# A change to a kernel

A Trainium2 kernel in raw Bass. Each change is traced through the code before it is run; then its result is given, and at the end why.

## The inputs

From the reference program:

~~~python
kernel_name = 'mk_dlrm_tower_d1_rec_r8_82cdd1'
~~~

The reference program's inputs, by name, type and shape:

~~~text
r_dense_x: float32 [2048, 128]
ids: int32 [2048, 26]
tbl_0: float32 [1250, 128]
tbl_1: float32 [1250, 128]
tbl_2: float32 [1250, 128]
tbl_3: float32 [12500, 128]
tbl_4: float32 [1250, 128]
tbl_5: float32 [12500, 128]
tbl_6: float32 [1000, 128]
tbl_7: float32 [125000, 128]
tbl_8: float32 [12500, 128]
tbl_9: float32 [12500, 128]
tbl_10: float32 [12500, 128]
tbl_11: float32 [1000, 128]
tbl_12: float32 [1000, 128]
tbl_13: float32 [1250, 128]
tbl_14: float32 [1000, 128]
tbl_15: float32 [1000, 128]
tbl_16: float32 [12500, 128]
tbl_17: float32 [1000, 128]
tbl_18: float32 [12500, 128]
tbl_19: float32 [12500, 128]
tbl_20: float32 [1250, 128]
tbl_21: float32 [1000, 128]
tbl_22: float32 [1250, 128]
tbl_23: float32 [1250, 128]
tbl_24: float32 [1000, 128]
tbl_25: float32 [1000, 128]
W_top1: float32 [479, 512]
b_top1: float32 [512]
W_top2: float32 [512, 256]
b_top2: float32 [256]
W_top3: float32 [256, 1]
~~~

## The kernel

This version passes the check below.

~~~python
from contextlib import ExitStack
import concourse.bass as bass
import numpy as np
from concourse import mybir
B, D, F = 2048, 128, 27
SIZES = [1250, 1250, 1250, 12500, 1250, 12500, 1000, 125000, 12500, 12500, 12500, 1000, 1000,
         1250, 1000, 1000, 12500, 1000, 12500, 12500, 1250, 1000, 1250, 1250, 1000, 1000]
P = 128
NB, TL, Q, G = 8, 2, 4, 32
C = B // NB
ROWS, CH = 125, 8
NT = 8
RESIDENT = [f for f in range(26) if SIZES[f] == ROWS * CH][:NT]
GATHERED = [f for f in range(26) if f not in RESIDENT]
NG = len(GATHERED)
ORDER = RESIDENT + GATHERED + [26]
FP = 32
H1, H2 = 512, 256
PAIRS = F * (F - 1) // 2
ZI, ZD = 9, 13
ZROWS = ZI * ZD
ZC = PAIRS // ZROWS
def pair_rows():
    flat = [28 * i + d for i in range(F - 1) for d in range(1, ZD + 1)]
    flat += [28 * i + 14 for i in range(PAIRS - len(flat))]
    return flat
def w1_order():
    def row(a, b):
        a, b = min(a, b), max(a, b)
        return a * (F - 1) - a * (a - 1) // 2 + b - a - 1
    rows = [row(ORDER[r // F], ORDER[r % F]) for r in pair_rows()]
    return np.array(rows + list(range(PAIRS, PAIRS + D)))
def build(nc, dense, row_ids, col_ids, tables, w1, b1, w2, b2, w3, y):
    fp32, f32r, i32 = mybir.dt.float32, mybir.dt.float32r, mybir.dt.int32
    ALU, ACT = mybir.AluOpType, mybir.ActivationFunctionType
    scratch = nc.dram_tensor("scratch", (F * F, C), fp32, kind="Internal").ap()
    row_ids_v = row_ids.rearrange("(b q t g) f -> b t g q f", b=NB, q=Q, t=TL)
    dense_v = dense.rearrange("(b q t g) d -> b t g q d", b=NB, q=Q, t=TL)
    with ExitStack() as ctx:
        def sb(name, shape, dt=fp32):
            return ctx.enter_context(nc.sbuf_tensor(name, shape, dt))
        def ps(name, shape, dt=fp32):
            return ctx.enter_context(nc.psum_tensor(name, shape, dt))
        def sem(name):
            return ctx.enter_context(nc.semaphore(name))
        ident = sb("ident", [P, P])
        rowid = sb("rowid", [P, CH])
        ids_all = sb("ids_all", [P, NB, TL, NG], i32)
        idx = sb("idx", [P, TL, NG], i32)
        idb = sb("idb", [P, NT, C], i32)
        stage = sb("stage", [P, 2, CH * D])
        tab_hi = sb("tab_hi", [P, NT, CH, D], f32r)
        tab_lo = sb("tab_lo", [P, NT, CH, D], f32r)
        onehot = sb("onehot", [P, CH, C], f32r)
        rows = sb("rows", [P, TL, NG + 1, D])
        et = sb("et", [P, TL, P, FP])
        zc = sb("zc", [P, F, TL * G])
        z = sb("z", [P, ZC, C])
        z_hi, z_lo = (sb(n, [P, ZC, C], f32r) for n in ("z_hi", "z_lo"))
        dense_hi, dense_lo = (sb(n, [P, C], f32r) for n in ("dense_hi", "dense_lo"))
        w1_hi, w1_lo = (sb(n, [P, ZC + 1, H1], f32r) for n in ("w1_hi", "w1_lo"))
        w2_hi, w2_lo = (sb(n, [P, H1 // P, H2], f32r) for n in ("w2_hi", "w2_lo"))
        w2_stage = sb("w2_stage", [P, H1 // P, H2])
        w3s = sb("w3s", [P, H2 // P])
        b1s = sb("b1s", [P, H1 // P])
        b2s = sb("b2s", [P, H2 // P])
        h1 = sb("h1", [P, H1 // P, C])
        h1_hi, h1_lo = (sb(n, [P, H1 // P, C], f32r) for n in ("h1_hi", "h1_lo"))
        h2 = sb("h2", [P, H2 // P, C])
        ys = sb("ys", [1, C])
        ring_t = [ps(f"ring_t{i}", [P, 512]) for i in range(2)]
        ring_m = [ps(f"ring_m{i}", [P, 512]) for i in range(2)]
        ring_g = [ps(f"ring_g{i}", [P, 8, P]) for i in range(2)]
        l1_bank = [ring_g[1][:, 4 * k:4 * k + 4, :].rearrange("p a c -> p (a c)") for k in range(2)]
        l2_bank, l3_bank = ring_m[1][:, :], ring_m[0][0:1, :]
        def feature(t, slot, n=1):
            return et[:, t, :, slot:slot + n].rearrange("d s f -> d f s")
        memset_done = sem("memset_done")
        consts_ready = sem("consts_ready")
        pad_ready = sem("pad_ready")
        ids0_loaded = sem("ids0_loaded")
        ids_loaded = sem("ids_loaded")
        idx_ready = sem("idx_ready")
        idb_loaded = sem("idb_loaded")
        dense_loaded = [sem(f"dense_loaded{t}") for t in range(TL)]
        gathered = [sem(f"gathered{t}") for t in range(TL)]
        table_loaded = [sem(f"table_loaded{i}") for i in range(2)]
        tiles_begun = sem("tiles_begun")
        weights_loaded = sem("weights_loaded")
        hi_ready = sem("hi_ready")
        lo_ready = sem("lo_ready")
        onehot_ready = sem("onehot_ready")
        onehot_used = sem("onehot_used")
        picked_copied = sem("picked_copied")
        t_full, t_free = sem("t_full"), sem("t_free")
        g_full, g_act, g_dve = sem("g_full"), sem("g_act"), sem("g_dve")
        dense_hi_ready, dense_lo_ready = sem("dense_hi_ready"), sem("dense_lo_ready")
        z_hi_ready, z_lo_ready = sem("z_hi_ready"), sem("z_lo_ready")
        h1_hi_ready, h1_lo_ready = sem("h1_hi_ready"), sem("h1_lo_ready")
        w2_loaded = sem("w2_loaded")
        scratch_written = sem("scratch_written")
        z_loaded = sem("z_loaded")
        l1_full, h1_ready = sem("l1_full"), sem("h1_ready")
        l2_full, h2_ready = sem("l2_full"), sem("h2_ready")
        l3_full, y_ready = sem("l3_full"), sem("y_ready")
        y_stored = sem("y_stored")
        PAIR = NT // 2
        TU = (NG + 1 + 3) // 4
        GU = G // 8
        ZDMA = 4
        STEPS = NT
        T_STEP = 2
        L1_STEP = 4
        def transposed(b, t):
            return (b * TL + t + 1) * TU
        def picked_before_mlp_ends(b):
            return NB * PAIR if isinstance(b, int) and b == NB - 1 else (b + 2) * PAIR
        def g_use(b, t, u):
            return b * (TL * GU) + t * GU + u
        def early(n, depth):
            return isinstance(n, int) and n < depth
        def turns0(b, j):
            first = 5 if early(b, 1) else T_STEP
            return range(TU)[2 * (j - first):2 * (j - first) + 2] if j >= first else []
        def turns1(u):
            return range(TU)[2 * (u - 1):2 * (u - 1) + 2] if u >= 1 else []
        block = ctx.enter_context(nc.Block())
        @block.sync
        def _(sp):
            def load_dense(b, t):
                sp.dma_start(rows[:, t, NG, :], dense_v[b, t]).then_inc(dense_loaded[t], 16)
            def load_idb(b):
                sp.dma_start(idb[:, :, :], col_ids[:, bass.ds(b * C, C)].partition_broadcast(P)).then_inc(idb_loaded, 16)
            def load_table(j):
                if j >= 2:
                    sp.wait_ge(hi_ready, j - 1)
                    sp.wait_ge(lo_ready, j - 1)
                src = tables[RESIDENT[j]].rearrange("(p c) d -> p (c d)", c=CH)
                for rows_ in (slice(0, 112), slice(112, ROWS)):
                    sp.dma_start(stage[rows_, j % 2, :], src[rows_]).then_inc(table_loaded[j % 2], 16)
            for t in range(TL):
                sp.dma_start(ids_all[:, 0, t, :], row_ids_v[0, t]).then_inc(ids0_loaded, 16)
            load_table(0)
            load_idb(0)
            for j in range(1, NT):
                load_table(j)
            for t in range(TL):
                load_dense(0, t)
            with sp.Fori(1, NB) as b:
                for t in range(TL):
                    sp.dma_start(ids_all[:, b, t, :], row_ids_v[b, t]).then_inc(ids_loaded, 16)
            for k in range(ZC + 1):
                if k % 2 == 0:
                    sp.wait_ge(hi_ready, NT - 1 + k // 2)
                    sp.wait_ge(lo_ready, NT - 1 + k // 2)
                n = ZROWS if k < ZC else D
                sp.dma_start(stage[0:n, k // 2, (k % 2) * H1:(k % 2 + 1) * H1],
                             w1[k * ZROWS:k * ZROWS + n]).then_inc(table_loaded[k // 2], 16)
            sp.dma_start(w2_stage[:, :, :], w2.rearrange("(k p) n -> p k n", p=P)).then_inc(w2_loaded, 16)
            sp.dma_start(w3s[:, :], w3).then_inc(weights_loaded, 16)
            sp.dma_start(b1s[:, :], b1).then_inc(weights_loaded, 16)
            sp.dma_start(b2s[:, :], b2).then_inc(weights_loaded, 16)
            def store_y(b):
                sp.wait_ge(y_ready, b + 1)
                sp.dma_start(y[bass.ds(b * C, C), :].rearrange("s o -> o s"), ys[:, :]).then_inc(y_stored, 16)
            def exchange(b):
                sp.wait_ge(g_act, (b + 1) * TL * GU)
                sp.wait_ge(g_dve, (b + 1) * TL * GU)
                if not early(b, 1):
                    sp.wait_ge(z_loaded, b * ZDMA * 16)
                for q in range(Q):
                    sp.dma_start(scratch.rearrange("(i j) c -> i j c", j=F)[:, :, q * TL * G:(q + 1) * TL * G],
                                 zc[32 * q:32 * q + F, :, :]).then_inc(scratch_written, 16)
                sp.wait_ge(scratch_written, (b + 1) * Q * 16)
                if not early(b, 1):
                    sp.wait_ge(z_lo_ready, b)
                base = scratch[0:1, :].offset
                for k in range(ZC):
                    n = min(ZI, F - 1 - ZI * k)
                    src = bass.AP(scratch.tensor, base + (28 * ZI * k + 1) * C, [[28 * C, n], [C, ZD], [1, C]])
                    sp.dma_start(z[0:n * ZD, k, :], src).then_inc(z_loaded, 16)
                src = bass.AP(scratch.tensor, base + 14 * C, [[28 * C, ZD], [1, C]])
                sp.dma_start(z[ZROWS - ZD:ZROWS, ZC - 1, :], src).then_inc(z_loaded, 16)
            def next_inputs(b):
                sp.wait_ge(onehot_ready, b * NT * CH)
                load_idb(b)
                for t in range(TL):
                    sp.wait_ge(t_full, transposed(b - 1, t))
                    load_dense(b, t)
            next_inputs(1)
            exchange(0)
            with sp.Fori(1, NB - 1) as b:
                next_inputs(b + 1)
                exchange(b)
                store_y(b - 1)
            exchange(NB - 1)
            store_y(NB - 2)
            store_y(NB - 1)
            sp.wait_ge(y_stored, NB * 16)
        @block.gpsimd
        def _(pool):
            def gather(t, indices):
                for k, f in enumerate(GATHERED):
                    pool.indirect_dma_start(
                        out=rows[:, t, k, :], out_offset=None, in_=tables[f],
                        in_offset=bass.IndirectOffsetOnAxis(ap=indices[:, k:k + 1], axis=0),
                    ).then_inc(gathered[t], 16)
            pool.memset(ident[:, :], 0.0).then_inc(memset_done, 1)
            pool.iota(rowid[:, :], pattern=[[1, CH]], base=0, channel_multiplier=CH,
                      allow_small_or_imprecise_dtypes=True).then_inc(consts_ready, 1)
            pool.wait_ge(memset_done, 1)
            pool.affine_select(out=ident[:, :], in_=ident[:, :], compare_op=ALU.not_equal, fill=1.0,
                               base=0, pattern=[[-1, P]], channel_multiplier=1).then_inc(consts_ready, 1)
            pool.wait_ge(ids0_loaded, TL * 16)
            for t in range(TL):
                gather(t, ids_all[:, 0, t, :])
            pool.wait_ge(ids_loaded, (NB - 1) * TL * 16)
            with pool.Fori(1, NB) as b:
                for t in range(TL):
                    pool.wait_ge(gathered[t], b * NG * 16)
                    pool.wait_ge(t_full, transposed(b - 1, t))
                    pool.tensor_copy(idx[:, t, :], ids_all[:, b, t, :]).then_inc(idx_ready, 1)
                    pool.wait_ge(idx_ready, (b - 1) * TL + t + 1)
                    pool.sem_inc(tiles_begun, 1)
                    gather(t, idx[:, t, :])
        @block.tensor
        def _(pe):
            def pick_rows(b, j):
                if j % 2 == 0 and not early(b * PAIR + j // 2, 2):
                    pe.wait_ge(picked_copied, b * PAIR + j // 2 - 1)
                if j == 0 and not early(b, 2):
                    pe.wait_ge(y_ready, b - 1)
                if early(b, 1):
                    pe.wait_ge(hi_ready, j + 1)
                    pe.wait_ge(lo_ready, j + 1)
                out = ring_m[(j // 2) % 2][:, (j % 2) * C:(j % 2 + 1) * C]
                for c in range(CH):
                    pe.wait_ge(onehot_ready, (b * NT + j) * CH + c + 1)
                    nc.tensor.matmul(out, tab_hi[0:ROWS, j, c, :], onehot[0:ROWS, c, :], start=(c == 0), stop=False)
                    nc.tensor.matmul(out, tab_lo[0:ROWS, j, c, :], onehot[0:ROWS, c, :],
                                     start=False, stop=(c == CH - 1)).then_inc(onehot_used, 1)
            def transpose_rows(b, t, u):
                if u == 0:
                    pe.wait_ge(gathered[t], (b + 1) * NG * 16)
                    pe.wait_ge(dense_loaded[t], (b + 1) * 16)
                n = (b * TL + t) * TU + u
                if not early(n, 2):
                    pe.wait_ge(t_free, n - 1)
                for f in range(4 * u, min(4 * u + 4, NG + 1)):
                    last = nc.tensor.transpose(ring_t[(t * TU + u) % 2][:, (f % 4) * P:(f % 4 + 1) * P],
                                               rows[:, t, f, :], ident[:, :])
                last.then_inc(t_full, 1)
            def products(b, t):
                pe.wait_ge(t_free, transposed(b, t))
                pe.wait_ge(picked_copied, (b + 1) * PAIR)
                for u in range(GU):
                    if t == 0:
                        for v in turns1(u):
                            transpose_rows(b, 1, v)
                    n = g_use(b, t, u)
                    if not early(n, 2):
                        pe.wait_ge(g_act, n - 1)
                        pe.wait_ge(g_dve, n - 1)
                    if t == 0 and not early(b, 1):
                        if u == 1:
                            layer2(b - 1)
                        if u == 2:
                            layer3(b - 1)
                    for k in range(8):
                        four = et[:, t, (8 * u + k) * Q:(8 * u + k + 1) * Q, :]
                        last = nc.tensor.matmul(ring_g[u % 2][:, k, 0:Q * F], four.rearrange("d s f -> d (s f)"),
                                                four[:, :, 0:F], start=True, stop=True)
                    last.then_inc(g_full, 1)
            def times(out, w_hi, w_lo, x_hi, x_lo, start, stop):
                nc.tensor.matmul(out, w_hi, x_lo, start=start, stop=False)
                nc.tensor.matmul(out, w_lo, x_hi, start=False, stop=False)
                return nc.tensor.matmul(out, w_hi, x_hi, start=False, stop=stop)
            def layer1(b, o):
                if o == 0:
                    pe.wait_ge(z_lo_ready, b + 1)
                    pe.wait_ge(dense_lo_ready, (b + 1) * TL)
                    pe.wait_ge(g_act, (b + 1) * TL * GU)
                    pe.wait_ge(g_dve, (b + 1) * TL * GU)
                out, cols = l1_bank[o // 2][:, (o % 2) * C:(o % 2 + 1) * C], slice(o * P, (o + 1) * P)
                for i in range(ZC + 1):
                    n = ZROWS if i < ZC else D
                    x_hi, x_lo = (z_hi[0:n, i, :], z_lo[0:n, i, :]) if i < ZC else (dense_hi[:, :], dense_lo[:, :])
                    last = times(out, w1_hi[0:n, i, cols], w1_lo[0:n, i, cols], x_hi, x_lo, i == 0, i == ZC)
                if o % 2 == 1:
                    last.then_inc(l1_full, 1)
            def layer2(b):
                pe.wait_ge(h1_lo_ready, (b + 1) * 2)
                pe.wait_ge(picked_copied, picked_before_mlp_ends(b))
                for o in range(H2 // P):
                    for i in range(H1 // P):
                        cols = slice(o * P, (o + 1) * P)
                        last = times(l2_bank[:, o * C:(o + 1) * C], w2_hi[:, i, cols], w2_lo[:, i, cols],
                                     h1_hi[:, i, :], h1_lo[:, i, :], i == 0, i == H1 // P - 1)
                last.then_inc(l2_full, 1)
            def layer3(b):
                pe.wait_ge(h2_ready, b + 1)
                for i in range(H2 // P):
                    last = nc.tensor.matmul(l3_bank[:, 0:C], w3s[:, i:i + 1], h2[:, i, :],
                                            start=(i == 0), stop=(i == H2 // P - 1))
                last.then_inc(l3_full, 1)
            pe.wait_ge(pad_ready, 1)
            pe.wait_ge(consts_ready, 2)
            def one_block(b):
                for j in range(STEPS):
                    for u in turns0(b, j):
                        transpose_rows(b, 0, u)
                    pick_rows(b, j)
                    if j >= L1_STEP and not early(b, 1):
                        layer1(b - 1, j - L1_STEP)
                for t in range(TL):
                    products(b, t)
            one_block(0)
            pe.wait_ge(weights_loaded, 3 * 16)
            pe.wait_ge(lo_ready, NT + 3)
            with pe.Fori(1, NB) as b:
                one_block(b)
            for o in range(H1 // P):
                layer1(NB - 1, o)
            layer2(NB - 1)
            layer3(NB - 1)
        @block.scalar
        def _(act):
            def copy_picked(b, jj):
                act.wait_ge(onehot_used, (b * NT + 2 * jj + 2) * CH)
                src = ring_m[jj % 2][:, :].rearrange("d (h q t g) -> d h q t g", h=2, q=Q, t=TL)
                for t in range(TL):
                    out = et[:, t, :, 2 * jj:2 * jj + 2].rearrange("d (g q) f -> d f q g", q=Q)
                    last = nc.scalar.copy(out, src[:, :, :, t, :])
                last.then_inc(picked_copied, 1)
            def copy_transposed(b, t, u):
                act.wait_ge(t_full, (b * TL + t) * TU + u + 1)
                nf = min(4, NG + 1 - 4 * u)
                nc.scalar.copy(feature(t, NT + 4 * u, nf),
                               ring_t[(t * TU + u) % 2][:, 0:nf * P].rearrange("d (f s) -> d f s", f=nf)).then_inc(t_free, 1)
            def copy_products(b, t):
                if t == 0 and not early(b, 1):
                    act.wait_ge(scratch_written, b * Q * 16)
                for u in range(GU):
                    if t == 0:
                        for v in turns1(u):
                            copy_transposed(b, 1, v)
                    if t == 0 and not early(b, 1):
                        if u == 1:
                            relu2(b - 1)
                        if u == 2:
                            copy_y(b - 1)
                    act.wait_ge(g_full, g_use(b, t, u) + 1)
                    for q in (0, 1):
                        last = nc.scalar.copy(
                            zc[32 * q:32 * q + F, :, t * G + 8 * u:t * G + 8 * u + 8].rearrange("i j s -> i s j"),
                            ring_g[u % 2][32 * q:32 * q + F, :, F * q:F * (q + 1)])
                    last.then_inc(g_act, 1)
            def relu1(b, k):
                act.wait_ge(l1_full, b * 2 + k + 1)
                if k == 0 and not early(b, 1):
                    act.wait_ge(h1_lo_ready, b * 2)
                for o in (2 * k, 2 * k + 1):
                    last = nc.scalar.activation(h1[:, o, :], l1_bank[k][:, (o % 2) * C:(o % 2 + 1) * C], ACT.Relu,
                                                bias=b1s[:, o:o + 1])
                last.then_inc(h1_ready, 1)
            def relu2(b):
                act.wait_ge(l2_full, b + 1)
                for o in range(H2 // P):
                    last = nc.scalar.activation(h2[:, o, :], l2_bank[:, o * C:(o + 1) * C], ACT.Relu, bias=b2s[:, o:o + 1])
                last.then_inc(h2_ready, 1)
            def copy_y(b):
                act.wait_ge(l3_full, b + 1)
                if not early(b, 1):
                    act.wait_ge(y_stored, b * 16)
                nc.scalar.copy(ys[0:1, :], l3_bank[:, 0:C]).then_inc(y_ready, 1)
            def step(b, j):
                for u in turns0(b, j):
                    copy_transposed(b, 0, u)
                if j % 2 == 1:
                    copy_picked(b, j // 2)
                if j in (L1_STEP + 1, L1_STEP + 3) and not early(b, 1):
                    relu1(b - 1, (j - L1_STEP) // 2)
            for j in range(NT):
                act.wait_ge(table_loaded[j % 2], 32 * (j // 2 + 1))
                nc.scalar.copy(tab_hi[0:ROWS, j, :, :].rearrange("p c d -> p (c d)"), stage[0:ROWS, j % 2, :]).then_inc(hi_ready, 1)
                if j >= 1:
                    step(0, j - 1)
            step(0, NT - 1)
            for t in range(TL):
                copy_products(0, t)
            for k in range(2):
                act.wait_ge(table_loaded[k], 32 * (NT // 2 + 1))
                for c in (2 * k, 2 * k + 1):
                    n = ZROWS if c < ZC else D
                    last = nc.scalar.copy(w1_hi[0:n, c, :], stage[0:n, k, (c % 2) * H1:(c % 2 + 1) * H1])
                last.then_inc(hi_ready, 1)
            act.wait_ge(w2_loaded, 16)
            nc.scalar.copy(w2_hi[:, :, :], w2_stage[:, :, :]).then_inc(hi_ready, 1)
            act.wait_ge(weights_loaded, 3 * 16)
            with act.Fori(1, NB) as b:
                for j in range(STEPS):
                    step(b, j)
                for t in range(TL):
                    copy_products(b, t)
            for k in range(2):
                relu1(NB - 1, k)
            relu2(NB - 1)
            copy_y(NB - 1)
        @block.vector
        def _(dve):
            def compare(b, j, chunks=range(CH)):
                if j == 0 and chunks[0] == 0:
                    dve.wait_ge(idb_loaded, (b + 1) * 16)
                for c in chunks:
                    n = (b * NT + j) * CH + c
                    if not early(n, CH):
                        dve.wait_ge(onehot_used, n - CH + 1)
                    nc.vector.tensor_scalar(onehot[0:ROWS, c, :], idb[0:ROWS, j, :],
                                            rowid[0:ROWS, c:c + 1], None, ALU.is_equal).then_inc(onehot_ready, 1)
            def split_dense(b, t):
                dve.wait_ge(t_free, transposed(b, t))
                if t == 0 and not early(b, 1):
                    dve.wait_ge(l1_full, b * 2)
                src = et[:, t, :, F - 1].rearrange("d (g q) -> d q g", q=Q)
                hi, lo = (x[:, :].rearrange("d (q t g) -> d q t g", q=Q, t=TL)[:, :, t, :] for x in (dense_hi, dense_lo))
                nc.vector.tensor_copy(hi, src).then_inc(dense_hi_ready, 1)
                dve.wait_ge(dense_hi_ready, b * TL + t + 1)
                nc.vector.tensor_tensor(lo, src, hi.bitcast(fp32), ALU.subtract).then_inc(dense_lo_ready, 1)
            def split_z(b):
                dve.wait_ge(z_loaded, (b + 1) * ZDMA * 16)
                if not early(b, 1):
                    dve.wait_ge(l1_full, b * 2)
                src, hi, lo = (x[0:ZROWS, :, :].rearrange("p k c -> p (k c)") for x in (z, z_hi, z_lo))
                nc.vector.tensor_copy(hi, src).then_inc(z_hi_ready, 1)
                dve.wait_ge(z_hi_ready, b + 1)
                nc.vector.tensor_tensor(lo, src, hi.bitcast(fp32), ALU.subtract).then_inc(z_lo_ready, 1)
            def split_h1(b, k):
                dve.wait_ge(h1_ready, b * 2 + k + 1)
                if k == 0 and not early(b, 1):
                    dve.wait_ge(l2_full, b)
                src, hi, lo = (x[:, 2 * k:2 * k + 2, :].rearrange("p k c -> p (k c)") for x in (h1, h1_hi, h1_lo))
                nc.vector.tensor_copy(hi, src).then_inc(h1_hi_ready, 1)
                dve.wait_ge(h1_hi_ready, b * 2 + k + 1)
                nc.vector.tensor_tensor(lo, src, hi.bitcast(fp32), ALU.subtract).then_inc(h1_lo_ready, 1)
            def copy_products(b, t, ahead=True):
                if t == 0 and not early(b, 1):
                    dve.wait_ge(scratch_written, b * Q * 16)
                for u in range(GU):
                    if t == TL - 1 and ahead:
                        compare(b + 1, 0, range(u * CH // GU, (u + 1) * CH // GU))
                    dve.wait_ge(g_full, g_use(b, t, u) + 1)
                    for q in (2, 3):
                        last = nc.vector.tensor_copy(
                            zc[32 * q:32 * q + F, :, t * G + 8 * u:t * G + 8 * u + 8].rearrange("i j s -> i s j"),
                            ring_g[u % 2][32 * q:32 * q + F, :, F * q:F * (q + 1)])
                    last.then_inc(g_dve, 1)
            nc.vector.memset(et[:, :, :, F:FP], 0.0).then_inc(pad_ready, 1)
            dve.wait_ge(consts_ready, 2)
            for j in range(NT):
                dve.wait_ge(hi_ready, j + 1)
                nc.vector.tensor_tensor(tab_lo[0:ROWS, j, :, :].rearrange("p c d -> p (c d)"), stage[0:ROWS, j % 2, :],
                                        tab_hi[0:ROWS, j, :, :].rearrange("p c d -> p (c d)").bitcast(fp32),
                                        ALU.subtract).then_inc(lo_ready, 1)
                compare(0, j)
            for t in range(TL):
                split_dense(0, t)
                copy_products(0, t)
            for k in range(2):
                dve.wait_ge(hi_ready, NT + k + 1)
                for c in (2 * k, 2 * k + 1):
                    n = ZROWS if c < ZC else D
                    last = nc.vector.tensor_tensor(w1_lo[0:n, c, :], stage[0:n, k, (c % 2) * H1:(c % 2 + 1) * H1],
                                                   w1_hi[0:n, c, :].bitcast(fp32), ALU.subtract)
                last.then_inc(lo_ready, 1)
            dve.wait_ge(hi_ready, NT + 3)
            nc.vector.tensor_tensor(w2_lo[:, :, :], w2_stage[:, :, :], w2_hi[:, :, :].bitcast(fp32),
                                    ALU.subtract).then_inc(lo_ready, 1)
            def rest_of_block(b, ahead):
                for j in range(1, STEPS):
                    compare(b, j)
                    if j == L1_STEP:
                        split_z(b - 1)
                split_h1(b - 1, 0)
                for t in range(TL):
                    split_dense(b, t)
                    if t == 0:
                        split_h1(b - 1, 1)
                    copy_products(b, t, ahead)
            with dve.Fori(1, NB - 1) as b:
                rest_of_block(b, True)
            rest_of_block(NB - 1, False)
            split_z(NB - 1)
            for k in range(2):
                split_h1(NB - 1, k)
def kernel(**inputs):
    import concourse.bacc as _bacc
    from concourse.bass_utils import run_bass_kernel_spmd as _run
    nc = _bacc.Bacc("TRN2", target_bir_lowering=False, num_devices=1)
    arrays, args = {}, {}
    def give(name, a):
        a = np.ascontiguousarray(a)
        arrays[f"in_{name}"] = a
        args[name] = nc.dram_tensor(f"in_{name}", a.shape, mybir.dt.from_np(a.dtype), kind="ExternalInput").ap()
        return args[name]
    tables = [give(f"tbl_{f}", inputs[f"tbl_{f}"]) for f in range(26)]
    dense = give("r_dense_x", inputs["r_dense_x"])
    ids = np.asarray(inputs["ids"])
    row_ids = give("row_ids", ids[:, GATHERED])
    col_ids = give("col_ids", ids[:, RESIDENT].T)
    w1 = give("W_top1", np.asarray(inputs["W_top1"])[w1_order()])
    w2 = give("W_top2", inputs["W_top2"])
    b1, b2, w3 = (give(n, np.asarray(inputs[n]).reshape(-1, P).T) for n in ("b_top1", "b_top2", "W_top3"))
    y = nc.dram_tensor("out_y", (B, 1), mybir.dt.float32, kind="ExternalOutput").ap()
    build(nc, dense, row_ids, col_ids, tables, w1, b1, w2, b2, w3, y)
    r = _run(nc, [arrays], core_ids=[0])
    return r.results[0]["out_y"]
~~~

## The check

Each version is built for the chip and then run in the instruction-level simulator with its race detector on. The run must end, and the outputs must be finite and agree with the reference within bounds. A version can fail by a data race, a semaphore race, a deadlock, NaN or inf, wrong values, a read of memory that it has not written, or a refusal by the build. The simulator fills memory that was never written with NaN and refuses most reads of bytes that still belong to an earlier tile. The race detector takes semaphore waits and drains, with what follows from them, as order. Queue order serves between TensorE's matmuls and transposes, except in the row-tile case below; on another engine it does not order a compute instruction's write after an earlier compute instruction's read, whatever the distance. It also counts as data races, when nothing orders them, two engines on one PSUM bank and 32-partition quadrant, reads included; two matmuls from different row tiles of one tiling mode into one bank and quadrant; and two Pool instructions in which different Q7 cores both read or both write the same 16 partitions, the cores being counted from each operand's start partition. A wait on an engine's compute instruction covers its earlier compute instructions. Most reads of SBUF or PSUM bytes last written under another tensor's name are refused, padding included.

## Change 1, to the kernel above

~~~diff
--- before.py
+++ after.py
@@ -81,7 +81,7 @@
         ids0_loaded = sem("ids0_loaded")
         ids_loaded = sem("ids_loaded")
         idx_ready = sem("idx_ready")
-        idb_loaded = sem("idb_loaded")
+        idb_loaded = [sem(f"idb_loaded{i}") for i in range(2)]
         dense_loaded = [sem(f"dense_loaded{t}") for t in range(TL)]
         gathered = [sem(f"gathered{t}") for t in range(TL)]
         table_loaded = [sem(f"table_loaded{i}") for i in range(2)]
@@ -95,7 +95,7 @@
         t_full, t_free = sem("t_full"), sem("t_free")
         g_full, g_act, g_dve = sem("g_full"), sem("g_act"), sem("g_dve")
         dense_hi_ready, dense_lo_ready = sem("dense_hi_ready"), sem("dense_lo_ready")
-        z_hi_ready, z_lo_ready = sem("z_hi_ready"), sem("z_lo_ready")
+        z_hi_ready, z_lo_ready = ([sem(f"{n}{k}") for k in range(ZC)] for n in ("z_hi_ready", "z_lo_ready"))
         h1_hi_ready, h1_lo_ready = sem("h1_hi_ready"), sem("h1_lo_ready")
         w2_loaded = sem("w2_loaded")
         scratch_written = sem("scratch_written")
@@ -109,8 +109,8 @@
         GU = G // 8
         ZDMA = 4
         STEPS = NT
-        T_STEP = 2
-        L1_STEP = 4
+        T_STEP = 5
+        L1_STEP = 6
         def transposed(b, t):
             return (b * TL + t + 1) * TU
         def picked_before_mlp_ends(b):
@@ -119,18 +119,20 @@
             return b * (TL * GU) + t * GU + u
         def early(n, depth):
             return isinstance(n, int) and n < depth
-        def turns0(b, j):
-            first = 5 if early(b, 1) else T_STEP
-            return range(TU)[2 * (j - first):2 * (j - first) + 2] if j >= first else []
-        def turns1(u):
-            return range(TU)[2 * (u - 1):2 * (u - 1) + 2] if u >= 1 else []
+        def turns0(j):
+            return range(TU)[2 * (j - T_STEP):2 * (j - T_STEP) + 2] if j >= T_STEP else []
+        def turns1(b, t, u):
+            if early(b, 1):
+                return range(TU) if (t, u) == (1, 0) else []
+            return range(TU)[2 * (u - 1):2 * (u - 1) + 2] if t == 0 and u >= 1 else []
         block = ctx.enter_context(nc.Block())
         @block.sync
         def _(sp):
             def load_dense(b, t):
                 sp.dma_start(rows[:, t, NG, :], dense_v[b, t]).then_inc(dense_loaded[t], 16)
             def load_idb(b):
-                sp.dma_start(idb[:, :, :], col_ids[:, bass.ds(b * C, C)].partition_broadcast(P)).then_inc(idb_loaded, 16)
+                for tabs, loaded in zip((slice(0, 1), slice(1, NT)), idb_loaded):
+                    sp.dma_start(idb[:, tabs, :], col_ids[tabs, bass.ds(b * C, C)].partition_broadcast(P)).then_inc(loaded, 16)
             def load_table(j):
                 if j >= 2:
                     sp.wait_ge(hi_ready, j - 1)
@@ -142,10 +144,12 @@
                 sp.dma_start(ids_all[:, 0, t, :], row_ids_v[0, t]).then_inc(ids0_loaded, 16)
             load_table(0)
             load_idb(0)
-            for j in range(1, NT):
-                load_table(j)
+            load_table(1)
             for t in range(TL):
                 load_dense(0, t)
+            for j in range(2, NT):
+                load_table(j)
+            sp.dma_start(w2_stage[:, :, :], w2.rearrange("(k p) n -> p k n", p=P)).then_inc(w2_loaded, 16)
             with sp.Fori(1, NB) as b:
                 for t in range(TL):
                     sp.dma_start(ids_all[:, b, t, :], row_ids_v[b, t]).then_inc(ids_loaded, 16)
@@ -156,7 +160,6 @@
                 n = ZROWS if k < ZC else D
                 sp.dma_start(stage[0:n, k // 2, (k % 2) * H1:(k % 2 + 1) * H1],
                              w1[k * ZROWS:k * ZROWS + n]).then_inc(table_loaded[k // 2], 16)
-            sp.dma_start(w2_stage[:, :, :], w2.rearrange("(k p) n -> p k n", p=P)).then_inc(w2_loaded, 16)
             sp.dma_start(w3s[:, :], w3).then_inc(weights_loaded, 16)
             sp.dma_start(b1s[:, :], b1).then_inc(weights_loaded, 16)
             sp.dma_start(b2s[:, :], b2).then_inc(weights_loaded, 16)
@@ -173,7 +176,7 @@
                                  zc[32 * q:32 * q + F, :, :]).then_inc(scratch_written, 16)
                 sp.wait_ge(scratch_written, (b + 1) * Q * 16)
                 if not early(b, 1):
-                    sp.wait_ge(z_lo_ready, b)
+                    sp.wait_ge(z_lo_ready[ZC - 1], b)
                 base = scratch[0:1, :].offset
                 for k in range(ZC):
                     n = min(ZI, F - 1 - ZI * k)
@@ -251,20 +254,24 @@
                                                rows[:, t, f, :], ident[:, :])
                 last.then_inc(t_full, 1)
             def products(b, t):
-                pe.wait_ge(t_free, transposed(b, t))
-                pe.wait_ge(picked_copied, (b + 1) * PAIR)
+                if t == 0:
+                    pe.wait_ge(t_free, transposed(b, 0))
+                    pe.wait_ge(picked_copied, (b + 1) * PAIR)
                 for u in range(GU):
-                    if t == 0:
-                        for v in turns1(u):
-                            transpose_rows(b, 1, v)
+                    for v in turns1(b, t, u):
+                        transpose_rows(b, 1, v)
+                    if t == 1 and u == 0:
+                        pe.wait_ge(t_free, transposed(b, 1))
                     n = g_use(b, t, u)
                     if not early(n, 2):
                         pe.wait_ge(g_act, n - 1)
                         pe.wait_ge(g_dve, n - 1)
                     if t == 0 and not early(b, 1):
                         if u == 1:
+                            pe.wait_ge(h1_ready, b * 2)
+                        if u == 2:
                             layer2(b - 1)
-                        if u == 2:
+                        if u == 3:
                             layer3(b - 1)
                     for k in range(8):
                         four = et[:, t, (8 * u + k) * Q:(8 * u + k + 1) * Q, :]
@@ -277,15 +284,17 @@
                 return nc.tensor.matmul(out, w_hi, x_hi, start=False, stop=stop)
             def layer1(b, o):
                 if o == 0:
-                    pe.wait_ge(z_lo_ready, b + 1)
+                    pe.wait_ge(lo_ready, NT + 3)
                     pe.wait_ge(dense_lo_ready, (b + 1) * TL)
                     pe.wait_ge(g_act, (b + 1) * TL * GU)
                     pe.wait_ge(g_dve, (b + 1) * TL * GU)
                 out, cols = l1_bank[o // 2][:, (o % 2) * C:(o % 2 + 1) * C], slice(o * P, (o + 1) * P)
-                for i in range(ZC + 1):
+                for i in [ZC, *range(ZC)]:
                     n = ZROWS if i < ZC else D
+                    if o == 0 and i < ZC:
+                        pe.wait_ge(z_lo_ready[i], b + 1)
                     x_hi, x_lo = (z_hi[0:n, i, :], z_lo[0:n, i, :]) if i < ZC else (dense_hi[:, :], dense_lo[:, :])
-                    last = times(out, w1_hi[0:n, i, cols], w1_lo[0:n, i, cols], x_hi, x_lo, i == 0, i == ZC)
+                    last = times(out, w1_hi[0:n, i, cols], w1_lo[0:n, i, cols], x_hi, x_lo, i == ZC, i == ZC - 1)
                 if o % 2 == 1:
                     last.then_inc(l1_full, 1)
             def layer2(b):
@@ -307,16 +316,16 @@
             pe.wait_ge(consts_ready, 2)
             def one_block(b):
                 for j in range(STEPS):
-                    for u in turns0(b, j):
+                    for u in turns0(j):
                         transpose_rows(b, 0, u)
                     pick_rows(b, j)
                     if j >= L1_STEP and not early(b, 1):
-                        layer1(b - 1, j - L1_STEP)
+                        for o in (0, 1):
+                            layer1(b - 1, 2 * (j - L1_STEP) + o)
                 for t in range(TL):
                     products(b, t)
             one_block(0)
             pe.wait_ge(weights_loaded, 3 * 16)
-            pe.wait_ge(lo_ready, NT + 3)
             with pe.Fori(1, NB) as b:
                 one_block(b)
             for o in range(H1 // P):
@@ -337,17 +346,27 @@
                 nf = min(4, NG + 1 - 4 * u)
                 nc.scalar.copy(feature(t, NT + 4 * u, nf),
                                ring_t[(t * TU + u) % 2][:, 0:nf * P].rearrange("d (f s) -> d f s", f=nf)).then_inc(t_free, 1)
+            def weight_hi(u):
+                if u == 0:
+                    act.wait_ge(w2_loaded, 16)
+                    nc.scalar.copy(w2_hi[:, :, :], w2_stage[:, :, :]).then_inc(hi_ready, 1)
+                elif u <= 2:
+                    k = u - 1
+                    act.wait_ge(table_loaded[k], 32 * (NT // 2 + 1))
+                    for c in (2 * k, 2 * k + 1):
+                        n = ZROWS if c < ZC else D
+                        last = nc.scalar.copy(w1_hi[0:n, c, :], stage[0:n, k, (c % 2) * H1:(c % 2 + 1) * H1])
+                    last.then_inc(hi_ready, 1)
             def copy_products(b, t):
                 if t == 0 and not early(b, 1):
                     act.wait_ge(scratch_written, b * Q * 16)
                 for u in range(GU):
-                    if t == 0:
-                        for v in turns1(u):
-                            copy_transposed(b, 1, v)
+                    for v in turns1(b, t, u):
+                        copy_transposed(b, 1, v)
                     if t == 0 and not early(b, 1):
-                        if u == 1:
+                        if u == 2:
                             relu2(b - 1)
-                        if u == 2:
+                        if u == 3:
                             copy_y(b - 1)
                     act.wait_ge(g_full, g_use(b, t, u) + 1)
                     for q in (0, 1):
@@ -355,6 +374,8 @@
                             zc[32 * q:32 * q + F, :, t * G + 8 * u:t * G + 8 * u + 8].rearrange("i j s -> i s j"),
                             ring_g[u % 2][32 * q:32 * q + F, :, F * q:F * (q + 1)])
                     last.then_inc(g_act, 1)
+                    if early(b, 1) and t == 0:
+                        weight_hi(u)
             def relu1(b, k):
                 act.wait_ge(l1_full, b * 2 + k + 1)
                 if k == 0 and not early(b, 1):
@@ -374,12 +395,14 @@
                     act.wait_ge(y_stored, b * 16)
                 nc.scalar.copy(ys[0:1, :], l3_bank[:, 0:C]).then_inc(y_ready, 1)
             def step(b, j):
-                for u in turns0(b, j):
+                for u in turns0(j):
                     copy_transposed(b, 0, u)
+                if j == L1_STEP + 1 and not early(b, 1):
+                    relu1(b - 1, 0)
                 if j % 2 == 1:
                     copy_picked(b, j // 2)
-                if j in (L1_STEP + 1, L1_STEP + 3) and not early(b, 1):
-                    relu1(b - 1, (j - L1_STEP) // 2)
+                if j == L1_STEP + 1 and not early(b, 1):
+                    relu1(b - 1, 1)
             for j in range(NT):
                 act.wait_ge(table_loaded[j % 2], 32 * (j // 2 + 1))
                 nc.scalar.copy(tab_hi[0:ROWS, j, :, :].rearrange("p c d -> p (c d)"), stage[0:ROWS, j % 2, :]).then_inc(hi_ready, 1)
@@ -388,14 +411,6 @@
             step(0, NT - 1)
             for t in range(TL):
                 copy_products(0, t)
-            for k in range(2):
-                act.wait_ge(table_loaded[k], 32 * (NT // 2 + 1))
-                for c in (2 * k, 2 * k + 1):
-                    n = ZROWS if c < ZC else D
-                    last = nc.scalar.copy(w1_hi[0:n, c, :], stage[0:n, k, (c % 2) * H1:(c % 2 + 1) * H1])
-                last.then_inc(hi_ready, 1)
-            act.wait_ge(w2_loaded, 16)
-            nc.scalar.copy(w2_hi[:, :, :], w2_stage[:, :, :]).then_inc(hi_ready, 1)
             act.wait_ge(weights_loaded, 3 * 16)
             with act.Fori(1, NB) as b:
                 for j in range(STEPS):
@@ -409,8 +424,8 @@
         @block.vector
         def _(dve):
             def compare(b, j, chunks=range(CH)):
-                if j == 0 and chunks[0] == 0:
-                    dve.wait_ge(idb_loaded, (b + 1) * 16)
+                if j <= 1 and chunks[0] == 0:
+                    dve.wait_ge(idb_loaded[j], (b + 1) * 16)
                 for c in chunks:
                     n = (b * NT + j) * CH + c
                     if not early(n, CH):
@@ -430,10 +445,11 @@
                 dve.wait_ge(z_loaded, (b + 1) * ZDMA * 16)
                 if not early(b, 1):
                     dve.wait_ge(l1_full, b * 2)
-                src, hi, lo = (x[0:ZROWS, :, :].rearrange("p k c -> p (k c)") for x in (z, z_hi, z_lo))
-                nc.vector.tensor_copy(hi, src).then_inc(z_hi_ready, 1)
-                dve.wait_ge(z_hi_ready, b + 1)
-                nc.vector.tensor_tensor(lo, src, hi.bitcast(fp32), ALU.subtract).then_inc(z_lo_ready, 1)
+                for k in range(ZC):
+                    src, hi, lo = (x[0:ZROWS, k, :] for x in (z, z_hi, z_lo))
+                    nc.vector.tensor_copy(hi, src).then_inc(z_hi_ready[k], 1)
+                    dve.wait_ge(z_hi_ready[k], b + 1)
+                    nc.vector.tensor_tensor(lo, src, hi.bitcast(fp32), ALU.subtract).then_inc(z_lo_ready[k], 1)
             def split_h1(b, k):
                 dve.wait_ge(h1_ready, b * 2 + k + 1)
                 if k == 0 and not early(b, 1):
@@ -442,6 +458,19 @@
                 nc.vector.tensor_copy(hi, src).then_inc(h1_hi_ready, 1)
                 dve.wait_ge(h1_hi_ready, b * 2 + k + 1)
                 nc.vector.tensor_tensor(lo, src, hi.bitcast(fp32), ALU.subtract).then_inc(h1_lo_ready, 1)
+            def weight_lo(u):
+                if u <= 2:
+                    dve.wait_ge(hi_ready, NT + u + 1)
+                if u == 0:
+                    nc.vector.tensor_tensor(w2_lo[:, :, :], w2_stage[:, :, :], w2_hi[:, :, :].bitcast(fp32),
+                                            ALU.subtract).then_inc(lo_ready, 1)
+                elif u <= 2:
+                    k = u - 1
+                    for c in (2 * k, 2 * k + 1):
+                        n = ZROWS if c < ZC else D
+                        last = nc.vector.tensor_tensor(w1_lo[0:n, c, :], stage[0:n, k, (c % 2) * H1:(c % 2 + 1) * H1],
+                                                       w1_hi[0:n, c, :].bitcast(fp32), ALU.subtract)
+                    last.then_inc(lo_ready, 1)
             def copy_products(b, t, ahead=True):
                 if t == 0 and not early(b, 1):
                     dve.wait_ge(scratch_written, b * Q * 16)
@@ -454,31 +483,23 @@
                             zc[32 * q:32 * q + F, :, t * G + 8 * u:t * G + 8 * u + 8].rearrange("i j s -> i s j"),
                             ring_g[u % 2][32 * q:32 * q + F, :, F * q:F * (q + 1)])
                     last.then_inc(g_dve, 1)
+                    if early(b, 1) and t == 0:
+                        weight_lo(u)
             nc.vector.memset(et[:, :, :, F:FP], 0.0).then_inc(pad_ready, 1)
             dve.wait_ge(consts_ready, 2)
             for j in range(NT):
+                compare(0, j)
                 dve.wait_ge(hi_ready, j + 1)
                 nc.vector.tensor_tensor(tab_lo[0:ROWS, j, :, :].rearrange("p c d -> p (c d)"), stage[0:ROWS, j % 2, :],
                                         tab_hi[0:ROWS, j, :, :].rearrange("p c d -> p (c d)").bitcast(fp32),
                                         ALU.subtract).then_inc(lo_ready, 1)
-                compare(0, j)
             for t in range(TL):
                 split_dense(0, t)
                 copy_products(0, t)
-            for k in range(2):
-                dve.wait_ge(hi_ready, NT + k + 1)
-                for c in (2 * k, 2 * k + 1):
-                    n = ZROWS if c < ZC else D
-                    last = nc.vector.tensor_tensor(w1_lo[0:n, c, :], stage[0:n, k, (c % 2) * H1:(c % 2 + 1) * H1],
-                                                   w1_hi[0:n, c, :].bitcast(fp32), ALU.subtract)
-                last.then_inc(lo_ready, 1)
-            dve.wait_ge(hi_ready, NT + 3)
-            nc.vector.tensor_tensor(w2_lo[:, :, :], w2_stage[:, :, :], w2_hi[:, :, :].bitcast(fp32),
-                                    ALU.subtract).then_inc(lo_ready, 1)
             def rest_of_block(b, ahead):
                 for j in range(1, STEPS):
                     compare(b, j)
-                    if j == L1_STEP:
+                    if j == L1_STEP - 1:
                         split_z(b - 1)
                 split_h1(b - 1, 0)
                 for t in range(TL):
~~~

### Trace

1. Hunks in order.
   - `idb_loaded` becomes two semaphores; `z_hi_ready` and `z_lo_ready` become lists of ZC=3.
   - `T_STEP`=5, `L1_STEP`=6; `turns0(j)` and `turns1(b,t,u)` are redefined.
   - `load_idb` becomes two DMAs (slots 0 and 1:8). Dense loads come after table 1, and the w2 load comes before the ids loop.
   - `exchange` waits on `z_lo_ready[2]`.
   - `products`: the waits move, an `h1_ready` wait is added at u=1, layer2 moves to u=2 and layer3 to u=3.
   - `layer1`: `lo_ready` wait inside, dense chunk first, per-chunk z waits, two o per step.
   - Scalar: `weight_hi` inside block 0, relu2 and copy_y one turn later, both relu1 calls in step 7.
   - Vector: `compare` waits per semaphore, `split_z` per chunk at j=5, `weight_lo` inside block 0, `compare(0,j)` before the tab_lo subtraction.

2. Constants: SIZES holds nine 1000s, so NT=8, NG=18, TU=(18+1+3)//4=5, GU=4, PAIR=4, PAIRS=351, ZROWS=117, ZC=3. `turns0`: j=5 gives 0,1; j=6 gives 2,3; j=7 gives 4. `turns1` for b≥1 at t=0: u=1 gives 0,1; u=2 gives 2,3; u=3 gives 4. In block 0, (t=1,u=0) gives 0..4. Every unit is issued once on both TensorE and ScalarE, so `t_full` and `t_free` still rise by 10 per block, and ring parity holds since 10 is even.

3. Is idb overwritten while read? `next_inputs(b+1)` waits `onehot_ready` (b+1)*64, meaning every compare of block b has completed. The readers wait `idb_loaded[j]` at j=0 and at j=1; j≥2 follow j=1 on VectorE. The ahead compare of (b+1,0) needs only semaphore 0 at (b+2)*16. Each semaphore has a single DMA per block, and the next is issued only after the wait on the previous one passed. The Trainium skill warns of two DMAs in flight on one semaphore; that does not arise here. The two destinations cover slots 0 and 1..7, the whole tile.

4. Startup order on VectorE: compare(0,j), then wait `hi_ready` j+1, then tab_lo j. Can compare(0,1) stall for ever? Its chunk 0 waits `onehot_used` 8-8+1=1, which pick_rows(0,0) gives after `hi_ready` 1 and `lo_ready` 1. tab_lo 0 was issued before compare(0,1), so it closes. ScalarE runs step(0,j-1) after tab_hi j; for j=2 copy_picked(0,0) needs picks 0 and 1, hence `lo_ready` 2, which of ScalarE needs only `hi_ready` 2. No cycle.

5. Weight counts. `hi_ready` is 8 after tables, then w2 gives 9, w1 half 0 gives 10, half 1 gives 11. `weight_lo(u)` waits NT+u+1 = 9, 10, 11: the same order. The sync queue waits 7 before overwriting stage[0] (last table j=6) and 8 before stage[1] (j=7), on both hi and lo; neither threshold involves w2. `table_loaded[k]` reaches 4*32+2*16=160=32*(4+1). `weight_hi(1)` blocks on a load that depends on no product, so block 0 proceeds. w2_stage is a separate buffer, written once and waited by `w2_loaded` 16.

6. The removed TensorE wait `lo_ready` NT+3 before the loop: who guards w1 and w2? `layer1` at o=0 waits 11, and VectorE reached 11 only after `hi_ready` 11, so both halves of w1 and w2 are written. layer2 runs later on the same queue. w3s remains covered by `weights_loaded` 48.

7. Block 0 second tile. TensorE at (t=1,u=0) transposes n=5..9, each waiting `t_free` n-1; ScalarE copies the same five at its (1,0) before waiting on `g_full`. TensorE then waits `t_free` 10. VectorE waits for 10 in split_dense(0,1), holding nothing those copies need. Sync's next_inputs(1) waits `t_full` 10 before exchange(0); nothing ahead of those transposes needs exchange(0). Closed by the interleaved `t_free` waits.

8. et reuse. Tile 0 slots in block b are written from step 5 after `t_full`; ScalarE already waited `g_full` for block b-1. VectorE's split_dense(b-1,0) read slot 26, ordered by `g_dve`, which TensorE waited in products(b-1,1), before the transpose. Tile 1: split_dense(b-1,1) is ordered by `dense_lo_ready` b*2, waited in layer1(b-1,0) at step 6, before the tile-1 transposes in products(b,0). Products(b,1) lacks its own `picked_copied` wait, but products(b,0) waited (b+1)*4 for copies that fill both tiles.

9. layer1(b-1) placement, middle trip b=3: step 6 does o=0,1, step 7 does o=2,3. o=0 waits `g_act` and `g_dve` 24, so ring_g[1] has been read out. The dense chunk starts with start=True (i==ZC), and the last chunk i=2 stops; three matmuls per chunk accumulate after the one start. Groups in one bank are sequential, so the second clear touches only finished sums. z chunk waits appear at o=0 alone; later o follow in queue order. relu1(2,0) reads bank 0 of ring_g[1] while o=2,3 write the other bank.

10. Could products(b,0) u=1 overwrite ring_g[1] before relu1 read it? Layer2 formerly stood there with `h1_lo_ready`. The new line `pe.wait_ge(h1_ready, b * 2)` is before the u=1 matmuls and covers both relu1 calls of block b-1. ScalarE reaches both in step 7, needing `l1_full` 2b, issued in TensorE step 7. No cycle: copy_picked(b,3) between them needs picks 6 and 7, which precede layer1 o=2,3 in the queue.

11. layer2 at u=2: `h1_lo_ready` 2b comes from split_h1(b-1,1), after split_dense(b,0), which waits `t_free` of tile 0 and `l1_full` 2b, both already available. Its bank ring_m[1] is released by `picked_copied` (b+1)*4. relu2 on ScalarE at u=2 precedes its `g_full` wait for u=2, as layer2 precedes those matmuls. At u=3 transpose 4 needs the copy of unit 2, made before relu2; layer3 then waits `h2_ready`, and copy_y follows at u=3. Next use of ring_m in block b+1 waits `y_ready` b, which copy_y(b-1) gives.

12. split_z at j=5, before compare(b,6): it waits `z_loaded` b*64 from exchange(b-1) and `l1_full` (b-1)*2. exchange(b-1) needs only block b-1 work. Each chunk waits its own hi semaphore before subtracting, respecting the skill's warning about a same-engine read after write. Does exchange(b) on chunk 2's semaphore alone protect z chunks 0 and 1? A wait on VectorE's last subtraction covers its earlier instructions. z_hi and z_lo are not overwritten until `l1_full`, after layer1 read them.

13. Last trips: block 7 uses ahead=False; the epilogue runs split_z(7) with `l1_full` 14, then layer1(7,o) with `z_lo_ready[i]` 8. relu1(7,k), split_h1, layer2 with picked 32, and copy_y wait attainable counts. Space does not grow, and few semaphores are added.

14. Weighing: no fault is met. The riskiest new access is the write of ring_g[1] in products(b,0) at u=1 against relu1's reads, closed by `pe.wait_ge(h1_ready, b * 2)`. Next is the reordering of `hi_ready`, closed by matching 9, 10, 11. The forecast is a pass.

Verdict before the run: it passes the check (chance of passing: 92 in 100).

### Result

The version passed the check.

## Why change 1 passed

A near version failed with a semaphore race:

~~~text
SemaphoreRace: DVE (I-1832) waits for semaphore $106 idb_loaded >= 16, which can be met by SP (I-56) (incremented it to 16) and also by SP (I-57) (incremented it to 32): on hardware the wait may pass after either.
~~~

From that version to this one (the hunks that bear on the fault; 4 others are left out):

~~~diff
--- before.py
+++ after.py
@@ -82,5 +82,5 @@
         ids_loaded = sem("ids_loaded")
         idx_ready = sem("idx_ready")
-        idb_loaded = sem("idb_loaded")
+        idb_loaded = [sem(f"idb_loaded{i}") for i in range(2)]
         dense_loaded = [sem(f"dense_loaded{t}") for t in range(TL)]
         gathered = [sem(f"gathered{t}") for t in range(TL)]
@@ -132,6 +132,6 @@
                 sp.dma_start(rows[:, t, NG, :], dense_v[b, t]).then_inc(dense_loaded[t], 16)
             def load_idb(b):
-                for tabs in (slice(0, 1), slice(1, NT)):
-                    sp.dma_start(idb[:, tabs, :], col_ids[tabs, bass.ds(b * C, C)].partition_broadcast(P)).then_inc(idb_loaded, 16)
+                for tabs, loaded in zip((slice(0, 1), slice(1, NT)), idb_loaded):
+                    sp.dma_start(idb[:, tabs, :], col_ids[tabs, bass.ds(b * C, C)].partition_broadcast(P)).then_inc(loaded, 16)
             def load_table(j):
                 if j >= 2:
@@ -268,4 +268,6 @@
                         pe.wait_ge(g_dve, n - 1)
                     if t == 0 and not early(b, 1):
+                        if u == 1:
+                            pe.wait_ge(h1_ready, b * 2)
                         if u == 2:
                             layer2(b - 1)
@@ -424,5 +426,5 @@
             def compare(b, j, chunks=range(CH)):
                 if j <= 1 and chunks[0] == 0:
-                    dve.wait_ge(idb_loaded, (2 * b + 1 + j) * 16)
+                    dve.wait_ge(idb_loaded[j], (b + 1) * 16)
                 for c in chunks:
                     n = (b * NT + j) * CH + c
~~~

The easiest place to break is the split of `load_idb` into two DMAs. The SP queue issues both with no wait between them, and VectorE's `compare` wants slot 0 before the other seven. The near version let both raise one `idb_loaded` by 16 and waited `(2 * b + 1 + j) * 16`. At b=0, j=0 that is 16, and the message says either SP I-56 or I-57 can meet it, so the wait does not prove that slot 0 landed. The deciding rule is in the message. The Trainium skill's DMA page says the same of the chip: the engines finish independently, and two DMAs in flight should not share a semaphore.

Here `zip((slice(0, 1), slice(1, NT)), idb_loaded)` gives each DMA its own semaphore, and `dve.wait_ge(idb_loaded[j], (b + 1) * 16)` waits for exactly that one at j=0 and j=1. Slots 2 to 7 follow the j=1 wait. The next block's pair is issued only after `sp.wait_ge(onehot_ready, b * NT * CH)`, so one semaphore never has two of its DMAs in flight.

The same diff adds `pe.wait_ge(h1_ready, b * 2)`. It orders the u=1 matmuls into `ring_g[1]` after `relu1(b - 1, 1)` has read it. What its absence alone would give is not run.

The trace in hindsight. The forecast was right. Step 3 decided it: one DMA per block on each `idb_loaded`, the next issued after `onehot_ready` (b+1)*64. Step 10 closed the other real risk. Step 8 is false in "Tile 0 slots in block b are written from step 5": `copy_picked(b, 0)` writes slots 0:2 of both tiles at step 1; the transposed slots 8 to 26 of tile 0 start at step 5. The order holds anyway, since ScalarE had waited `g_full` for all of block b-1. The pass settles, for the simulator, the `hi_ready` sequence 9, 10, 11, the startup order of step 4 and the absence of a cycle in steps 7, 10 and 11. No step rested on a left-out line.

To carry over. When one DMA is split in two that are in flight together, so that a consumer can start on the first part, check that each part raises its own semaphore and that each reader waits on the one for its part. A running count short of the total on a semaphore shared by DMAs in flight together does not say which DMA landed.
